# A change to a kernel

A Trainium2 kernel in Tile for eight cores. Each change is traced through the code before it is run; then its result is given, and at the end why.

## The inputs

From the reference program:

~~~python
kernel_name = 'mk_metaformer_d1_conv_nchw512_c7bd1d'
~~~

The reference program's inputs, by name, type and shape, before any split over the cores:

~~~text
x: bfloat16 [8, 512, 32, 32]
L0_conv_Wq: bfloat16 [512, 512]
L0_conv_bq: bfloat16 [512]
L0_conv_Wk: bfloat16 [512, 512]
L0_conv_bk: bfloat16 [512]
L0_conv_Wv: bfloat16 [512, 512]
L0_conv_bv: bfloat16 [512]
L0_conv_Wo: bfloat16 [512, 512]
L0_conv_bo: bfloat16 [512]
L0_ffn_Wa: bfloat16 [3, 160, 160]
L0_ffn_ba: bfloat16 [3, 160]
L0_ffn_Ws: bfloat16 [3, 160, 160]
L0_ffn_bs: bfloat16 [3, 160]
~~~

## The kernel

This version passes the check below.

~~~python
from concourse import bass, mybir
from concourse.kernels.custom_comms.operand import get_peer_info
from concourse.masks import make_identity
F32 = mybir.dt.float32
BF = mybir.dt.bfloat16
FP16 = mybir.dt.float16
I32 = mybir.dt.int32
AF = mybir.ActivationFunctionType
ALU = mybir.AluOpType
AX = mybir.AxisListType
ENG = mybir.EngineType
MAGIC = 12582912.0
RC_LO, RC_HI = 1e-25, 1e28
CORES = ("core_a", "core_b", "hbm")
CT_ORDER = [0, 2, 3, 1]
def input_shard_spec():
    return {"x": (CORES, None, None, None)}
def chip_cores(arm):
    by_rank = {}
    k = int(arm) - int(arm) % 8
    for p in range(8):
        other = type(arm)(k + p, n=512)
        by_rank[other.logical % 8] = other.pa
    return by_rank
def kernel(tc, ins, outs):
    nc = tc.nc
    with (
        tc.sbuf_pool(name="keep", bufs=1) as keep,
        tc.sbuf_pool(name="work", bufs=2) as work,
        tc.psum_pool(name="ps_s", bufs=2) as ps_s,
        tc.psum_pool(name="ps_o", bufs=2) as ps_o,
        tc.psum_pool(name="ps_m", bufs=2) as ps_m,
    ):
        every = [keep.tile([128, 7, 4, 512], BF, name=f"every{p}") for p in range(2)]
        early_cm = tc.sbuf_pool(name="early", bufs=1)
        with tc.collective(
            replica_groups=[list(range(8))], shared_outs=[e[:] for e in every], sems=6
        ) as cc:
            with tc.manual_schedule(engines={ENG.PE}):
                _body(tc, nc, ins, outs, keep, work, ps_s, ps_o, ps_m, every, cc, early_cm)
def _body(tc, nc, ins, outs, keep, work, ps_s, ps_o, ps_m, every, cc, early_cm):
    early = early_cm.__enter__()
    nc.scalar.preload_act_table_set("natural_log_exp_and_others")
    x = keep.tile([128, 4, 1024], BF, name="x")
    xd = ins["x"][0].rearrange("(t p) h w -> p t (h w)", p=128)
    for t in range(4):
        nc.sync.dma_start(out=x[:, t, :], in_=xd[:, t, :])
    wnat = {}
    for n in ("Wq", "Wk", "Wv", "Wo"):
        wnat[n] = (keep if n == "Wo" else early).tile([128, 4, 512], BF, name=f"nat{n}")
        if n == "Wo":
            continue
        nc.sync.dma_start(out=wnat[n][:], in_=ins["L0_conv_" + n][:, :].rearrange("(t p) c -> p t c", p=128))
    bq = keep.tile([128, 4], BF, name="bq")
    nc.gpsimd.dma_start(out=bq[:], in_=ins["L0_conv_bq"].rearrange("(t p) -> p t", p=128))
    brow = keep.tile([1, 2, 512], BF, name="brow")
    nc.gpsimd.dma_start(out=brow[:, 0, :], in_=ins["L0_conv_bv"].rearrange("(o c) -> o c", o=1))
    nc.gpsimd.dma_start(out=brow[:, 1, :], in_=ins["L0_conv_bo"].rearrange("(o c) -> o c", o=1))
    ident = keep.tile([128, 128], BF, name="ident")
    make_identity(nc, ident[:])
    ident16 = keep.tile([128, 128], FP16, name="ident16")
    nc.vector.tensor_copy(ident16[:], ident[:])
    mean_c = keep.tile([128, 1], BF, name="mean_c")
    nc.vector.memset(mean_c[:], 1.0 / 512)
    est_w = keep.tile([128, 128], BF, name="est_w")
    nc.vector.memset(est_w[:], -1.35 * 0.125 / 256)
    ones1 = keep.tile([1, 128], BF, name="ones1")
    nc.vector.memset(ones1[:], 1.0)
    ones_p = keep.tile([128, 1], BF, name="ones_p")
    nc.vector.memset(ones_p[:], 1.0)
    warm_src = keep.tile([128, 512], BF, name="warm_src")
    nc.vector.memset(warm_src[:], 0.0)
    def keep_warm(p, n):
        for i in range(n):
            nc.tensor.matmul(p, lhsT=warm_src[:, 0:128], rhs=warm_src[:], start=True, stop=True)
    def moments(sp, k0, n, veps, eps):
        nc.vector.tensor_tensor(out=veps, in0=sp[:, k0:k0 + n, 0], in1=sp[:, k0:k0 + n, 0], op=ALU.mult)
        nc.vector.tensor_tensor(out=veps, in0=sp[:, k0:k0 + n, 1], in1=veps, op=ALU.subtract)
        nc.vector.tensor_scalar(veps, veps, 0.0, eps, op0=ALU.max, op1=ALU.add)
    def repeat_rows(dst, rows, lo, n, width):
        for i in range(n):
            nc.tensor.matmul(dst[:, i // 4, 128 * (i % 4):128 * (i % 4) + 128],
                             lhsT=ident16[0:width, lo + i:lo + i + 1].to_broadcast([width, 128]), rhs=rows,
                             start=i % 4 == 0, stop=i % 4 == 3, skip_group_check=True)
    warm = ps_m.tile([128, 512], F32, name="warm", tag="m")
    keep_warm(warm[:], 8)
    xsq = early.tile([128, 4, 1024], BF, name="xsq")
    for t in range(4):
        nc.vector.tensor_tensor(out=xsq[:, t, :], in0=x[:, t, :], in1=x[:, t, :], op=ALU.mult)
    xn = keep.tile([128, 4, 1024], FP16, name="xn")
    sp_x = ps_o.tile([128, 8, 2], F32, name="sp_x", tag="o")
    for t in range(4):
        for w, src in enumerate((x, xsq)):
            for k in range(8):
                nc.tensor.matmul(sp_x[:, k, w:w + 1], lhsT=src[:, t, 128 * k:128 * k + 128], rhs=mean_c[:],
                                 start=t == 0 and w == 0 and k == 0, stop=t == 3 and w == 1 and k == 7, skip_group_check=True)
    mv_x = early.tile([128, 8, 2], F32, name="mv_x")
    nc.vector.tensor_copy(mv_x[:], sp_x[:])
    veps_x = early.tile([128, 8], F32, name="veps_x")
    moments(mv_x, 0, 8, veps_x[:], 1e-6)
    mr_x = early.tile([128, 16], FP16, name="mr_x")
    nc.vector.tensor_copy(mr_x[:, 0:8], mv_x[:, :, 0])
    nc.scalar.activation(veps_x[:], veps_x[:], AF.Ln)
    nc.scalar.activation(mr_x[:, 8:16], veps_x[:], AF.Exp, scale=-0.5)
    keep_warm(warm[:], 2)
    rows_ps = ps_o.tile([16, 128], FP16, name="rows_ps", tag="o")
    nc.tensor.transpose(rows_ps[:], mr_x[:], ident16[:])
    rows_x = early.tile([16, 128], FP16, name="rows_x")
    nc.vector.tensor_copy(rows_x[:], rows_ps[:])
    m_ps = ps_s.tile([128, 2, 512], F32, name="m_ps", tag="s")
    r_ps = ps_s.tile([128, 2, 512], F32, name="r_ps", tag="s")
    m16 = early.tile([128, 2, 64, 8], FP16, name="m16")
    r16 = early.tile([128, 2, 64, 8], FP16, name="r16")
    def by_par(ap):
        return ap.rearrange("p (cl par e) -> p par cl e", par=2, e=8)
    def normalize_x(par):
        for dst, src in ((m16, m_ps), (r16, r_ps)):
            nc.scalar.activation(dst[:, par], by_par(src[:].rearrange("p a b -> p (a b)"))[:, par], AF.Copy)
        for t in range(4):
            eng = nc.gpsimd if t == 3 else nc.vector
            xc = early.tile([128, 64, 8], FP16, name="xc", bufs=4)
            eng.tensor_tensor(out=xc[:], in0=by_par(x[:, t, :])[:, par], in1=m16[:, par], op=ALU.subtract)
            eng.tensor_tensor(out=xn[:, t, 512 * par:512 * par + 512].rearrange("p (a b) -> p a b", b=8), in0=xc[:], in1=r16[:, par],
                              op=ALU.mult)
    wT = {n: keep.tile([128, 4, 512], BF, name=f"t{n}") for n in ("Wq", "Wk", "Wv", "Wo")}
    def transpose_w(n, ct, on_act):
        p = ps_m.tile([128, 4, 128], BF, name="p", tag="m")
        for ot in range(4):
            nc.tensor.transpose(p[:, ot, :], wnat[n][:, ot, 128 * ct:128 * ct + 128], ident[:])
        dst = wT[n][:, ct, :].rearrange("p (a b) -> p a b", a=4)
        if on_act:
            nc.scalar.activation(dst, p[:], AF.Copy)
        else:
            nc.vector.tensor_copy(dst, p[:])
    bv_rep = keep.tile([128, 512], F32, name="bv_rep")
    bo_rep = keep.tile([128, 512], F32, name="bo_rep")
    xb = keep.tile([128, 4, 1024], BF, name="xb")
    def bias_rows(i):
        p = ps_m.tile([128, 512], F32, name="p", tag="m")
        nc.tensor.matmul(p[:], lhsT=ones1[:], rhs=brow[:, i, :], start=True, stop=True)
        nc.scalar.activation((bv_rep, bo_rep)[i][:], p[:], AF.Copy)
        if i == 1:
            for t in range(4):
                for n in range(2):
                    nc.gpsimd.tensor_tensor(out=xb[:, t, 512 * n:512 * n + 512], in0=x[:, t, 512 * n:512 * n + 512],
                                            in1=bo_rep[:], op=ALU.add)
    qT = [keep.tile([128, 2048], FP16, name=f"qT{par}") for par in range(2)]
    kT = keep.tile([128, 4096], FP16, name="kT")
    v = keep.tile([128, 8, 8, 65], BF, name="v")
    nc.gpsimd.memset(v[:, :, :, 64:65], 1.0)
    def project_q(hp, par, on_act=False):
        p = ps_m.tile([128, 512], F32, name="p", tag="m")
        for t in range(4):
            nc.tensor.matmul(p[:], lhsT=wT["Wq"][:, t, 128 * hp:128 * hp + 128], rhs=xn[:, t, 512 * par:512 * par + 512],
                             start=t == 0, stop=t == 3)
        src = p[:].rearrange("p (cl a j) -> p cl a j", a=2, j=4)
        dst = qT[par][:, 512 * hp:512 * hp + 512].rearrange("p (a cl j) -> p cl a j", a=2, j=4)
        if on_act:
            nc.scalar.activation(dst, src, AF.Identity, bias=bq[:, hp:hp + 1])
        else:
            nc.vector.tensor_scalar(dst, src, bq[:, hp:hp + 1], None, op0=ALU.add)
    def project_k(hp, n, on_act=False):
        p = ps_m.tile([128, 512], F32, name="p", tag="m")
        for t in range(4):
            nc.tensor.matmul(p[:], lhsT=wT["Wk"][:, t, 128 * hp:128 * hp + 128], rhs=xn[:, t, 512 * n:512 * n + 512],
                             start=t == 0, stop=t == 3)
        if on_act:
            nc.scalar.activation(kT[:, 1024 * hp + 512 * n:1024 * hp + 512 * n + 512], p[:], AF.Copy)
        else:
            nc.vector.tensor_copy(kT[:, 1024 * hp + 512 * n:1024 * hp + 512 * n + 512], p[:])
    def project_v(kt):
        p = ps_m.tile([128, 512], F32, name="p", tag="m")
        for t in range(4):
            nc.tensor.matmul(p[:], lhsT=xn[:, t, 128 * kt:128 * kt + 128], rhs=wT["Wv"][:, t, :], start=t == 0, stop=t == 3)
        nc.vector.tensor_tensor(out=v[:, kt, :, 0:64], in0=p[:].rearrange("p (h d) -> p h d", h=8),
                                in1=bv_rep[:].rearrange("p (h d) -> p h d", h=8), op=ALU.add)
    shift = [keep.tile([128, 1], F32, name=f"shift{h}") for h in range(4)]
    rm = [keep.tile([128, 2], BF, name=f"rm{h}") for h in range(4)]
    def estimate_a(hp):
        for h in range(2):
            rows = slice(64 * h, 64 * h + 64)
            p = ps_m.tile([128, 128], F32, name="p", tag="m")
            nc.tensor.matmul(p[:], lhsT=qT[0][rows, 512 * hp:512 * hp + 512:4], rhs=kT[rows, 1024 * hp:1024 * hp + 512:4],
                             start=True, stop=True)
            nc.vector.tensor_reduce(rm[hp][:, h:h + 1], p[:], axis=AX.X, op=ALU.max)
    def estimate_b(hp):
        p2 = ps_m.tile([128, 1], F32, name="p2", tag="m")
        for h in range(2):
            nc.tensor.matmul(p2[:], lhsT=est_w[:], rhs=rm[hp][:, h:h + 1], start=h == 0, stop=h == 1)
        nc.vector.tensor_copy(shift[hp][:], p2[:])
    oT = [keep.tile([128, 2048], BF, name=f"oT{par}") for par in range(2)]
    rc_all = keep.tile([128, 8, 8], F32, name="rc_all")
    on_of = {}
    def normalize(par, hp, h, o):
        if h == 0:
            on_of[par, hp] = work.tile([128, 2, 2, 2, 64], BF, name="on")
        on = on_of[par, hp]
        ov = o[:, 0:260].rearrange("p (t e) -> p t e", e=65)
        rc = rc_all[:, 4 * par + hp, 4 * h:4 * h + 4]
        nc.vector.reciprocal(rc, ov[:, :, 64])
        nc.vector.tensor_tensor(
            out=on[:, h].rearrange("p c j d -> p j c d"),
            in0=ov[:, :, 0:64].rearrange("p (j c) d -> p j c d", j=2),
            in1=rc.rearrange("p (j c) -> p j c", j=2).unsqueeze(3).to_broadcast([128, 2, 2, 64]),
            op=ALU.mult)
    def transpose_o(par, hp):
        on = on_of[par, hp]
        p = ps_m.tile([128, 4, 128], BF, name="p", tag="m")
        for h in range(2):
            for c in range(2):
                nc.tensor.transpose(p[:, 2 * h + c, :], on[:, h, c].rearrange("p j d -> p (j d)"), ident[:])
        nc.vector.tensor_copy(oT[par][:, 512 * hp:512 * hp + 512], p[:].rearrange("p a b -> p (a b)"))
    def scores(par, hp, kt):
        s = ps_s.tile([128, 2, 512], F32, name="s", tag="s")
        for h in range(2):
            nc.tensor.matmul(s[:, h, :], lhsT=kT[64 * h:64 * h + 64, 1024 * hp + 128 * kt:1024 * hp + 128 * kt + 128],
                             rhs=qT[par][64 * h:64 * h + 64, 512 * hp:512 * hp + 512], start=True, stop=True)
        pt = work.tile([128, 2, 512], BF, name="pt", bufs=4)
        nc.scalar.activation(pt[:], s[:], AF.Exp, bias=shift[hp][:], scale=0.125)
        return pt
    def values(o, hp, h, kt, pt):
        for t in range(4):
            nc.tensor.matmul(o[:, 65 * t:65 * t + 65], lhsT=pt[:, h, 128 * t:128 * t + 128],
                             rhs=v[:, kt, 2 * hp + h, :], start=kt == 0 and t == 0, stop=kt == 7 and t == 3,
                             skip_group_check=True)
    def attention(groups, fillers, before):
        pts = {}
        o = {}
        for i in range(len(groups) + 1):
            for f in before.get(i, ()):
                f()
            if i < len(groups):
                par, hp, kt = groups[i]
                pts[i] = [scores(par, hp, kt), scores(par, hp, kt + 1)]
            fill = list(fillers.get(i, ()))
            half = len(fill) // 2 if i < len(groups) else 0
            for f in fill[:half]:
                f()
            if i > 0:
                par, hp, kt = groups[i - 1]
                for h in range(2):
                    if kt == 0:
                        o[h] = ps_o.tile([128, 512], F32, name="o", tag="o")
                    for d in range(2):
                        values(o[h], hp, h, kt + d, pts[i - 1][d])
                    if kt == 6:
                        normalize(par, hp, h, o[h])
            for f in fill[half:]:
                f()
    flag = [keep.tile([1, 1], I32, name=f"flag{par}") for par in range(2)]
    def check_sums(par):
        rcs = rc_all[:, 4 * par:4 * par + 4, :]
        inside = work.tile([128, 4, 8], F32, name="inside")
        nc.vector.tensor_scalar(inside[:], rcs, RC_LO, RC_HI, op0=ALU.max, op1=ALU.min)
        nc.vector.tensor_tensor(out=inside[:], in0=inside[:], in1=rcs, op=ALU.is_equal)
        low = work.tile([128, 1], BF, name="low")
        nc.vector.tensor_reduce(low[:], inside[:].rearrange("p a b -> p (a b)"), axis=AX.X, op=ALU.min)
        n_ok = ps_m.tile([1, 1], F32, name="n_ok", tag="m")
        nc.tensor.matmul(n_ok[:], lhsT=low[:], rhs=ones_p[:], start=True, stop=True)
        nc.vector.tensor_scalar(flag[par][:], n_ok[:], 127.5, None, op0=ALU.is_lt)
    def attention_by_row_max(par, scratch, scratch2):
        pr, ptx = scratch[:, 0:2, :], scratch[:, 2:4, :].rearrange("p a (b c) -> p (a b) c", c=128)
        ks, qs = scratch2[:, 0:2, :].bitcast(FP16), scratch2[:, 2, 0:256].bitcast(FP16)
        vf = v[:].rearrange("p k h e -> p k (h e)")
        s = ps_s.tile([128, 2, 512], F32, name="s", tag="s")
        with tc.For_i(0, 4, 1) as hp, tc.For_i(0, 2, 1) as c:
            on = work.tile([128, 2, 2, 64], BF, name="onx", bufs=1)
            nc.vector.tensor_copy(ks, kT[:, bass.ds(hp * 1024, 1024)].rearrange("p (a b) -> p a b", a=2))
            for a in range(2):
                nc.vector.tensor_copy(qs[:, 128 * a:128 * a + 128], qT[par][:, bass.ds(hp * 512 + c * 128 + 256 * a, 128)])
            for h in range(2):
                rows = slice(64 * h, 64 * h + 64)
                for a in range(2):
                    for n in range(2):
                        nc.tensor.matmul(s[:, n, :], lhsT=qs[rows, 128 * a:128 * a + 128], rhs=ks[rows, n, :],
                                         start=True, stop=True)
                    top = work.tile([128, 1], F32, name="top")
                    nc.vector.tensor_reduce(top[:], s[:].rearrange("p a b -> p (a b)"), axis=AX.X, op=ALU.max)
                    nc.vector.tensor_scalar(top[:], top[:], -0.125, None, op0=ALU.mult)
                    nc.scalar.activation(pr, s[:], AF.Exp, bias=top[:], scale=0.125)
                    p = ps_m.tile([128, 8, 128], BF, name="p", tag="m")
                    for kt in range(8):
                        nc.tensor.transpose(p[:, kt, :], pr[:, kt // 4, 128 * (kt % 4):128 * (kt % 4) + 128], ident[:])
                    nc.vector.tensor_copy(ptx, p[:])
                    o = ps_m.tile([128, 65], F32, name="o", tag="m")
                    for kt in range(8):
                        nc.tensor.matmul(o[:], lhsT=ptx[:, kt, :], rhs=vf[:, kt, bass.ds(hp * 130 + 65 * h, 65)],
                                         start=kt == 0, stop=kt == 7)
                    rc = work.tile([128, 1], F32, name="rc")
                    nc.vector.reciprocal(rc[:], o[:, 64:65])
                    nc.vector.tensor_scalar(on[:, h, a, :], o[:, 0:64], rc[:], None, op0=ALU.mult)
            p = ps_m.tile([128, 2, 128], BF, name="p", tag="m")
            for h in range(2):
                nc.tensor.transpose(p[:, h, :], on[:, h].rearrange("p a d -> p (a d)"), ident[:])
                nc.vector.tensor_copy(oT[par][:, bass.ds(hp * 512 + c * 128 + 256 * h, 128)], p[:, h, :])
    nat1 = keep.tile([128, 3, 128], BF, name="nat1")
    nat2 = keep.tile([128, 3, 384], BF, name="nat2")
    nat3 = keep.tile([4, 384], BF, name="nat3")
    w1T = keep.tile([128, 3, 128], BF, name="w1T")
    w2T = keep.tile([128, 3, 3, 128], BF, name="w2T")
    w3T = keep.tile([128, 3, 4], BF, name="w3T")
    for tl in (nat1, nat2, nat3):
        nc.gpsimd.memset(tl[:], 0.0)
    for i, (wn, bn) in enumerate((("Wa", "ba"), ("Ws", "bs"))):
        w, b = ins["L0_ffn_" + wn], ins["L0_ffn_" + bn]
        col = lambda l, lo, hi: b[l, lo:hi].rearrange("(p o) -> p o", o=1)
        r = 256 + 32 * i
        q = nc.sync
        q.dma_start(out=nat1[:, i, 0:37], in_=w[0, 0:128, 0:37])
        q.dma_start(out=nat1[:, i, 37:38], in_=col(0, 0, 128))
        q.dma_start(out=nat1[32 * i:32 * i + 32, 2, 0:37], in_=w[0, 128:160, 0:37])
        q.dma_start(out=nat1[32 * i:32 * i + 32, 2, 37:38], in_=col(0, 128, 160))
        q.dma_start(out=nat2[:, i, 128 * i:128 * i + 128], in_=w[1, 0:128, 0:128])
        q.dma_start(out=nat2[:, i, r:r + 32], in_=w[1, 0:128, 128:160])
        q.dma_start(out=nat2[:, i, 320:321], in_=col(1, 0, 128))
        q.dma_start(out=nat2[32 * i:32 * i + 32, 2, 128 * i:128 * i + 128], in_=w[1, 128:160, 0:128])
        q.dma_start(out=nat2[32 * i:32 * i + 32, 2, r:r + 32], in_=w[1, 128:160, 128:160])
        q.dma_start(out=nat2[32 * i:32 * i + 32, 2, 320:321], in_=col(1, 128, 160))
        q.dma_start(out=nat3[2 * i:2 * i + 2, 128 * i:128 * i + 128], in_=w[2, 100:102, 0:128])
        q.dma_start(out=nat3[2 * i:2 * i + 2, r:r + 32], in_=w[2, 100:102, 128:160])
        q.dma_start(out=nat3[2 * i:2 * i + 2, 320:321], in_=col(2, 100, 102))
    nc.gpsimd.memset(nat1[64:65, 2, 37:38], 1.0)
    nc.gpsimd.memset(nat2[64:65, 2, 320:321], 1.0)
    for t in range(4):
        for a in range(2):
            nc.sync.dma_start(out=wnat["Wo"][:, t, :].rearrange("p (j a d) -> p j a d", a=2, j=4)[:, :, a],
                              in_=ins["L0_conv_Wo"][128 * t:128 * t + 128, 256 * a:256 * a + 256].rearrange("p (j d) -> p j d", j=4))
    for i in range(3):
        nc.gpsimd.tensor_copy(nat1[:, i, 64:102], nat1[:, i, 0:38])
    def ffn_weights(u):
        p = ps_m.tile([128, 3, 128], BF, name="p", tag="m")
        if u == 0:
            for i in range(3):
                nc.tensor.transpose(p[:, i, :], nat1[:, i, :], ident[:])
            nc.vector.tensor_copy(w1T[:], p[:])
        elif u < 4:
            for ot in range(3):
                nc.tensor.transpose(p[:, ot, :], nat2[:, ot, 128 * (u - 1):128 * u], ident[:])
            nc.vector.tensor_copy(w2T[:, u - 1], p[:])
        else:
            for i in range(3):
                nc.tensor.transpose(p[:, i, 0:4], nat3[:, 128 * i:128 * i + 128], ident[0:4, 0:4])
            nc.vector.tensor_copy(w3T[:], p[:, :, 0:4])
    pw = keep.tile([128, 4, 16], BF, name="pw")
    iota = keep.tile([128, 16], F32, name="iota")
    for i in range(16):
        nc.gpsimd.memset(pw[:, :, i:i + 1], 16.0 - i)
        nc.gpsimd.memset(iota[:, i:i + 1], MAGIC + i)
    def project_out(par, hp):
        p = ps_m.tile([128, 512], F32, name="p", tag="m")
        for j in range(4):
            nc.tensor.matmul(p[:], lhsT=oT[par][:, 512 * hp + j:512 * hp + 512:4], rhs=wT["Wo"][:, j, :],
                             start=j == 0, stop=j == 3)
        nc.vector.tensor_tensor(out=tt[par][:, hp, :], in0=p[:], in1=xb[:, hp, 512 * par:512 * par + 512], op=ALU.add)
        eng = nc.vector if par == 1 and hp == 3 else nc.gpsimd
        eng.tensor_tensor(out=tsq[par][:, hp, :], in0=tt[par][:, hp, :], in1=tt[par][:, hp, :], op=ALU.mult)
    st = {}
    def small_psum(par, shape, dt, name):
        if par == 1:
            return ps_o.tile(shape, dt, name=name, tag="o")
        return ps_m.tile(shape, dt, name=name, tag="m")
    def first_tile(par):
        p = ps_m.tile([128, 4, 128], BF, name="p", tag="m")
        for k in range(4):
            nc.tensor.transpose(p[:, k, :], tt[par][:, 0, 128 * k:128 * k + 128], ident[:])
        nc.vector.tensor_copy(tT[par][:], p[:])
    def token_stats(par, hps):
        if ("sp", par) not in st:
            if par == 1:
                st["sp", par] = ps_s.tile([128, 4, 2], F32, name="sp", tag="s")
            else:
                st["sp", par] = ps_m.tile([128, 4, 2], F32, name="sp", tag="m")
        sp = st["sp", par]
        for hp in hps:
            for w, src in enumerate((tt[par], tsq[par])):
                for k in range(4):
                    nc.tensor.matmul(sp[:, k, w:w + 1], lhsT=src[:, hp, 128 * k:128 * k + 128], rhs=mean_c[:],
                                     start=hp == 0 and w == 0 and k == 0, stop=hp == 3 and w == 1 and k == 3, skip_group_check=True)
    def token_norm(par):
        mv = late.tile([128, 4, 2], F32, name="mv")
        nc.vector.tensor_copy(mv[:], st["sp", par][:])
        veps = late.tile([128, 4], F32, name="veps")
        moments(mv, 0, 4, veps[:], 1e-5)
        rs = late.tile([128, 4], F32, name="rs")
        nc.scalar.activation(rs[:], veps[:], AF.Ln)
        nc.scalar.activation(rs[:], rs[:], AF.Exp, scale=-0.5)
        th = late.tile([128, 4], F32, name="th")
        nc.vector.tensor_tensor(out=th[:], in0=veps[:], in1=rs[:], op=ALU.mult)
        nc.vector.scalar_tensor_tensor(out=th[:], in0=th[:], scalar=0.5, in1=mv[:, :, 0], op0=ALU.mult, op1=ALU.add)
        rw = late.tile([128, 8], FP16, name="rw")
        nc.vector.tensor_scalar(rw[:, 0:4], rs[:], 1.0, None, op0=ALU.add)
        mr = late.tile([128, 4], F32, name="mrt")
        nc.vector.tensor_tensor(out=mr[:], in0=mv[:, :, 0], in1=rs[:], op=ALU.mult)
        nc.vector.tensor_scalar(rw[:, 4:8], mr[:], -60000.0, 60000.0, op0=ALU.max, op1=ALU.min)
        st["mv"], st["rs"], st["th"], st["rw"] = mv, rs, th, rw
    def features(par):
        mv, rs, th, t0 = st["mv"], st["rs"], st["th"], tT[par]
        wt = late.tile([128, 4, 64], BF, name="wt")
        for k in range(4):
            nc.vector.scalar_tensor_tensor(out=wt[:, k, :], in0=t0[:, k, 16:80], scalar=th[:, k:k + 1],
                                           in1=pw[:].rearrange("p g i -> p (g i)"), op0=ALU.is_gt, op1=ALU.mult)
        top = late.tile([128, 4, 4], F32, name="top4")
        nc.vector.tensor_reduce(top[:].rearrange("p k (s b) -> p k b s", b=2),
                                wt[:].rearrange("p k (b s i) -> p k b s i", b=2, i=16), axis=AX.X, op=ALU.max)
        nib = late.tile([128, 4, 4], F32, name="nib")
        nc.vector.tensor_scalar(nib[:], top[:], -1.0, 16.0, op0=ALU.mult, op1=ALU.add)
        fv = st["feat", par][:].rearrange("p k (s c) -> p k s c", s=2)
        fks = st["feat", par][:].rearrange("p k (s c) -> p (k s) c", s=2)
        pairs = "p k (s b) -> p (k s) b"
        nc.vector.scalar_tensor_tensor(out=fks[:, :, 0:2], in0=top[:].rearrange(pairs, b=2), scalar=0.0,
                                       in1=nib[:].rearrange(pairs, b=2), op0=ALU.is_gt, op1=ALU.mult)
        xv = late.tile([128, 4, 2], F32, name="xv")
        nc.vector.tensor_tensor(out=xv[:], in0=t0[:, :, 105:107], in1=mv[:, :, 0:1].to_broadcast([128, 4, 2]), op=ALU.subtract)
        nc.vector.tensor_tensor(out=fv[:, :, :, 35:37], in0=xv[:].unsqueeze(2).to_broadcast([128, 4, 2, 2]),
                                in1=rs[:].unsqueeze(2).unsqueeze(3).to_broadcast([128, 4, 2, 2]), op=ALU.mult)
    def empty_features(par):
        feat = late.tile([128, 4, 128], BF, name="feat", bufs=1)
        nc.gpsimd.memset(feat[:], 0.0)
        nc.gpsimd.memset(feat[:, :, 37:38], 1.0)
        nc.gpsimd.memset(feat[:, :, 101:102], 1.0)
        st["feat", par] = feat
    def norm_rows(par):
        p = small_psum(par, [8, 128], FP16, "p")
        nc.tensor.transpose(p[:], st["rw"][:], ident16[:])
        rows = late.tile([8, 128], FP16, name="rows")
        nc.scalar.activation(rows[:], p[:], AF.Copy)
        r1 = late.tile([128, 512], FP16, name="r1")
        mr = late.tile([128, 512], FP16, name="mr2")
        for i, dst in enumerate((r1, mr)):
            pb = ps_m.tile([128, 1, 512], F32, name="pb", tag="m")
            repeat_rows(pb, rows[:], 4 * i, 4, 8)
            nc.scalar.activation(dst[:], pb[:, 0, :], AF.Copy)
        st["r1"], st["mr"] = r1, mr
    def results(par):
        r1, mr = st["r1"], st["mr"]
        for slot, ct in enumerate(CT_ORDER):
            eng = nc.gpsimd if slot == 3 else nc.vector
            c2 = late.tile([128, 512], BF, name="c2", bufs=2)
            eng.tensor_tensor(out=c2[:], in0=tt[par][:, ct, :], in1=r1[:], op=ALU.mult)
            eng.tensor_tensor(out=fin[par][:, slot, :], in0=c2[:], in1=mr[:], op=ALU.subtract)
    def hidden(par):
        feat = st["feat", par]
        pT = small_psum(par, [128, 4, 128], BF, "pT")
        for k in range(4):
            nc.tensor.transpose(pT[:, k, :], feat[:, k, :], ident[:])
        fT = late.tile([128, 512], BF, name="fT")
        nc.vector.tensor_copy(fT[:].rearrange("p (a b) -> p a b", a=4), pT[:])
        f = late.tile([128, 4, 3], F32, name="f")
        nc.vector.tensor_tensor(out=f[:], in0=tT[par][:, :, 0:3], in1=st["th"][:].unsqueeze(2).to_broadcast([128, 4, 3]), op=ALU.is_gt)
        msk = late.tile([128, 4, 2], F32, name="msk")
        tmp = late.tile([128, 4], F32, name="tmp")
        nc.vector.tensor_tensor(out=msk[:, :, 0], in0=f[:, :, 0], in1=f[:, :, 1], op=ALU.mult)
        nc.vector.tensor_tensor(out=tmp[:], in0=f[:, :, 0], in1=msk[:, :, 0], op=ALU.subtract)
        nc.vector.tensor_tensor(out=msk[:, :, 1], in0=tmp[:], in1=f[:, :, 2], op=ALU.mult)
        act1 = late.tile([128, 4], F32, name="act1")
        nc.vector.tensor_tensor(out=act1[:], in0=msk[:, :, 0], in1=msk[:, :, 1], op=ALU.add)
        act2 = late.tile([128, 4], F32, name="act2")
        nc.vector.tensor_scalar(act2[:], act1[:], 2.0, None, op0=ALU.mult)
        yield
        h1 = late.tile([128, 3, 2, 512], BF, name="h1")
        h2 = late.tile([128, 3, 2, 512], BF, name="h2")
        def relu(dst, src, k):
            if k % 2 == 0:
                nc.scalar.activation(dst, src, AF.Relu)
            else:
                nc.vector.tensor_scalar(dst, src, 0.0, None, op0=ALU.max)
        def hid_psum(s):
            if par == 1 and s == 1:
                return ps_o.tile([128, 512], F32, name="ph", tag="o")[:]
            return ps_m.tile([128, 512], F32, name="ph", tag="m")[:]
        for o in range(3):
            ph = [hid_psum(s) for s in range(2)]
            for s in range(2):
                nc.tensor.matmul(ph[s], lhsT=w1T[64 * s:64 * s + 64, o, :], rhs=fT[64 * s:64 * s + 64, :], start=True, stop=True)
            for s in range(2):
                relu(h1[:, o, s, :], ph[s], s)
            yield
        for o in range(3):
            dts = [(0, 2), (1, 2), (0, 1, 2)][o]
            for s in range(2):
                ph = hid_psum(s)
                for d in dts:
                    nc.tensor.matmul(ph, lhsT=w2T[:, d, o, :], rhs=h1[:, d, s, :], start=d == dts[0], stop=d == dts[-1])
                relu(h2[:, o, s, :], ph, s)
                yield
        py = small_psum(par, [128, 4, 2, 4], F32, "py")
        for k in range(4):
            for s in range(2):
                for d in range(3):
                    nc.tensor.matmul(py[:, k, s, :], lhsT=h2[:, d, s, 128 * k:128 * k + 128], rhs=w3T[:, d, :],
                                     start=k == 0 and s == 0 and d == 0, stop=k == 3 and s == 1 and d == 2, skip_group_check=True)
        ya = late.tile([128, 2, 4, 2, 2], F32, name="ya")
        for n in range(2):
            nc.vector.tensor_tensor(out=ya[:, n], in0=py[:, :, :, 2 * n:2 * n + 2],
                                    in1=msk[:, :, n].unsqueeze(2).unsqueeze(3).to_broadcast([128, 4, 2, 2]), op=ALU.mult)
        y = late.tile([128, 4, 2, 2], F32, name="y")
        nc.vector.tensor_tensor(out=y[:], in0=ya[:, 0], in1=ya[:, 1], op=ALU.add)
        rr = late.tile([128, 4, 2], F32, name="rr")
        nc.vector.tensor_scalar(rr[:], y[:, :, :, 0], 0.0, 15.0, op0=ALU.max, op1=ALU.min)
        rm_ = late.tile([128, 4, 2], F32, name="rm_")
        nc.vector.tensor_scalar(rm_[:], rr[:], MAGIC, None, op0=ALU.add)
        oh = late.tile([128, 4, 33], BF, name="oh")
        eq = late.tile([128, 4, 2, 16], F32, name="eq")
        nc.vector.tensor_tensor(out=eq[:], in0=rm_[:].unsqueeze(3).to_broadcast([128, 4, 2, 16]),
                                in1=iota[:].unsqueeze(1).unsqueeze(1).to_broadcast([128, 4, 2, 16]), op=ALU.is_equal)
        nc.vector.tensor_tensor(out=oh[:, :, 0:32], in0=eq[:].rearrange("p k s i -> p k (s i)"),
                                in1=act2[:].unsqueeze(2).to_broadcast([128, 4, 32]), op=ALU.mult)
        nc.vector.scalar_tensor_tensor(out=oh[:, :, 32], in0=y[:, :, 1, 1], scalar=0.5, in1=act1[:], op0=ALU.is_gt, op1=ALU.mult)
        yield
        pO = small_psum(par, [33, 4, 128], BF, "pO")
        for k in range(4):
            nc.tensor.transpose(pO[:, k, :], oh[:, k, :], ident[:])
        f1 = fin[par][0:33, 3, :]
        nc.vector.tensor_tensor(out=f1, in0=pO[:].rearrange("p a b -> p (a b)"), in1=f1, op=ALU.add)
    out_d = outs[0].rearrange("b (t p) h w -> p b t (h w)", p=128)
    PIECES = [[(0, 2, 0, 128)], [(2, 3, 0, 128), (3, 4, 33, 128)], [(3, 4, 0, 33)]]
    def send(par, parts):
        for arm in tc.SwitchCoreId([ENG.Pool, ENG.SP]):
            r = arm.logical % 8
            cores = chip_cores(arm)
            if r == 0 and par == 0 and 0 in parts:
                cc.wait_entry_barrier(synchronizes=[e[:] for e in every])
            for part in parts:
                sem = cc.sems[3 * par + part]
                if r != 0:
                    info = get_peer_info(arm.pa, cores[0])
                    for lo, hi, p0, p1 in PIECES[part]:
                        cc.remote_dma(every[par][p0:p1, r - 1, lo:hi, :], fin[par][p0:p1, lo:hi, :], remote_sem=sem,
                                      pid=info.peer_pid, routing_id=info.peer_routing_id, dma_engine_mask=info.peer_dma_mask)
                    continue
                cols = slice(512 * par, 512 * par + 512)
                for lo, hi, p0, p1 in PIECES[part]:
                    for slot in range(lo, hi):
                        nc.sync.dma_start(out=out_d[p0:p1, 0, CT_ORDER[slot], cols], in_=fin[par][p0:p1, slot, :])
                n_sem = sum(bin(get_peer_info(cores[q], arm.pa).peer_dma_mask).count("1") for q in range(1, 8))
                cc.wait_inc(sem, n_sem * len(PIECES[part]), acquire=[every[par][p0:p1, :, lo:hi, :] for lo, hi, p0, p1 in PIECES[part]])
                for lo, hi, p0, p1 in PIECES[part]:
                    for slot in range(lo, hi):
                        nc.sync.dma_start(out=out_d[p0:p1, 1:8, CT_ORDER[slot], cols], in_=every[par][p0:p1, :, slot, :])
    def later(f, *args):
        return lambda: f(*args)
    def add(i, *f):
        fillers[i].append(later(*f))
    def mend(par):
        again = nc.values_load(flag[par][:], min_val=0, max_val=1)
        with tc.If(again == 1):
            attention_by_row_max(par, tsq[1], tt[1])
            if par == 1:
                for hp in range(4):
                    project_out(1, hp)
                first_tile(1)
                token_stats(1, range(4))
    repeat_rows(m_ps, rows_x[:], 0, 8, 16)
    repeat_rows(r_ps, rows_x[:], 8, 8, 16)
    normalize_x(0)
    for ct in range(4):
        transpose_w("Wq", ct, ct > 1)
    for ct in range(4):
        transpose_w("Wk", ct, True)
    keep_warm(warm[:], 2)
    project_k(0, 0, True)
    project_q(0, 0, True)
    normalize_x(1)
    bias_rows(0)
    for ct in range(4):
        transpose_w("Wv", ct, True)
    estimate_a(0)
    project_v(0)
    estimate_b(0)
    project_v(1)
    early_cm.__exit__(None, None, None)
    late_cm = tc.sbuf_pool(name="late", bufs=1, reuse_waits="tile")
    late = late_cm.__enter__()
    tt = [late.tile([128, 4, 512], BF, name=f"t{par}") for par in range(2)]
    tsq = [late.tile([128, 4, 512], BF, name=f"tsq{par}") for par in range(2)]
    fin = [late.tile([128, 4, 512], BF, name=f"fin{par}") for par in range(2)]
    tT = [late.tile([128, 4, 128], BF, name=f"tT{par}") for par in range(2)]
    groups = [(par, hp, kt) for par in range(2) for hp in range(4) for kt in range(0, 8, 2)]
    fillers = {i: [] for i in range(len(groups) + 1)}
    add(0, project_v, 2)
    add(0, project_v, 3)
    add(0, project_k, 0, 1)
    add(1, project_v, 4)
    add(1, project_v, 5)
    add(2, project_v, 6)
    add(2, project_v, 7)
    add(2, project_q, 1, 0)
    add(3, project_k, 1, 0)
    add(3, estimate_a, 1)
    add(3, estimate_b, 1)
    add(4, project_k, 1, 1)
    add(4, bias_rows, 1)
    for hp in (2, 3):
        g = 4 * hp - 4
        add(g + 1, project_q, hp, 0)
        add(g + 2, project_k, hp, 0)
        add(g + 3, estimate_a, hp)
        add(g + 3, estimate_b, hp)
        add(g + 4, project_k, hp, 1)
    add(13, project_q, 0, 1)
    for j in range(4):
        add(11 + j, transpose_w, "Wo", j, False)
    for u in range(5):
        add(13 + u // 2, ffn_weights, u)
    for par in range(2):
        for hp in range(4):
            g = 16 * par + 4 * hp + 5
            if g <= len(groups):
                fillers[g].insert(0, later(transpose_o, par, hp))
    add(17, check_sums, 0)
    before = {18: [later(mend, 0)]}
    add(17, project_q, 1, 1)
    add(18, project_out, 0, 0)
    add(18, project_out, 0, 1)
    add(19, project_out, 0, 2)
    add(19, project_out, 0, 3)
    add(20, first_tile, 0)
    add(20, empty_features, 0)
    add(20, token_stats, 0, range(4))
    add(20, token_norm, 0)
    add(20, project_q, 2, 1)
    add(21, features, 0)
    add(21, norm_rows, 0)
    add(21, results, 0)
    hid0 = hidden(0)
    step0 = lambda: next(hid0, None)
    for g in (22, 23, 24, 24, 25, 25, 26, 27, 27, 28, 29, 30):
        add(g, step0)
    add(22, project_out, 1, 0)
    add(23, project_q, 3, 1)
    add(24, send, 0, (0, 1))
    add(26, project_out, 1, 1)
    add(28, first_tile, 1)
    add(30, empty_features, 1)
    add(30, project_out, 1, 2)
    add(31, send, 0, (2,))
    add(32, token_stats, 1, range(3))
    attention(groups, fillers, before)
    transpose_o(1, 3)
    project_out(1, 3)
    check_sums(1)
    token_stats(1, (3,))
    mend(1)
    token_norm(1)
    features(1)
    norm_rows(1)
    results(1)
    for _ in hidden(1):
        pass
    send(1, (0, 1, 2))
    late_cm.__exit__(None, None, None)
~~~

## The check

Each version is built for the chip and then run in the instruction-level simulator with its race detector on. The run must end, and the outputs must be finite and agree with the reference within bounds. A version can fail by a data race, a semaphore race, a deadlock, NaN or inf, wrong values, a read of memory that it has not written, or a refusal by the build. The simulator fills memory that was never written with NaN and refuses most reads of bytes that still belong to an earlier tile. Tile gives a tile its slot at its first write; tiles of one tag take their slots in the order in which the code first writes them, while other ready work may be reordered; a deadlock over slots is found when the kernel is built.

## Change 1, to the kernel above

~~~diff
--- before.py
+++ after.py
@@ -68,6 +68,19 @@
     nc.vector.memset(ones1[:], 1.0)
     ones_p = keep.tile([128, 1], BF, name="ones_p")
     nc.vector.memset(ones_p[:], 1.0)
+    wT = {n: keep.tile([128, 4, 512], BF, name=f"t{n}") for n in ("Wq", "Wk", "Wv", "Wo")}
+    def transpose_w(n, ct, on_act):
+        if n != "Wo" and ct % 2 == 1:
+            p = ps_o.tile([128, 4, 128], BF, name="p", tag="o")
+        else:
+            p = ps_m.tile([128, 4, 128], BF, name="p", tag="m")
+        for ot in range(4):
+            nc.tensor.transpose(p[:, ot, :], wnat[n][:, ot, 128 * ct:128 * ct + 128], ident[:])
+        dst = wT[n][:, ct, :].rearrange("p (a b) -> p a b", a=4)
+        if on_act:
+            nc.scalar.activation(dst, p[:], AF.Copy)
+        else:
+            nc.vector.tensor_copy(dst, p[:])
     warm_src = keep.tile([128, 512], BF, name="warm_src")
     nc.vector.memset(warm_src[:], 0.0)
     def keep_warm(p, n):
@@ -82,8 +95,9 @@
             nc.tensor.matmul(dst[:, i // 4, 128 * (i % 4):128 * (i % 4) + 128],
                              lhsT=ident16[0:width, lo + i:lo + i + 1].to_broadcast([width, 128]), rhs=rows,
                              start=i % 4 == 0, stop=i % 4 == 3, skip_group_check=True)
-    warm = ps_m.tile([128, 512], F32, name="warm", tag="m")
-    keep_warm(warm[:], 8)
+    m_ps = ps_s.tile([128, 2, 512], F32, name="m_ps", tag="s")
+    r_ps = ps_s.tile([128, 2, 512], F32, name="r_ps", tag="s")
+    keep_warm(r_ps[:, 0, :], 6)
     xsq = early.tile([128, 4, 1024], BF, name="xsq")
     for t in range(4):
         nc.vector.tensor_tensor(out=xsq[:, t, :], in0=x[:, t, :], in1=x[:, t, :], op=ALU.mult)
@@ -94,6 +108,8 @@
             for k in range(8):
                 nc.tensor.matmul(sp_x[:, k, w:w + 1], lhsT=src[:, t, 128 * k:128 * k + 128], rhs=mean_c[:],
                                  start=t == 0 and w == 0 and k == 0, stop=t == 3 and w == 1 and k == 7, skip_group_check=True)
+        if t < 3:
+            keep_warm(r_ps[:, 0, :], 2)
     mv_x = early.tile([128, 8, 2], F32, name="mv_x")
     nc.vector.tensor_copy(mv_x[:], sp_x[:])
     veps_x = early.tile([128, 8], F32, name="veps_x")
@@ -102,13 +118,12 @@
     nc.vector.tensor_copy(mr_x[:, 0:8], mv_x[:, :, 0])
     nc.scalar.activation(veps_x[:], veps_x[:], AF.Ln)
     nc.scalar.activation(mr_x[:, 8:16], veps_x[:], AF.Exp, scale=-0.5)
-    keep_warm(warm[:], 2)
+    for ct in range(2):
+        transpose_w("Wq", ct, False)
     rows_ps = ps_o.tile([16, 128], FP16, name="rows_ps", tag="o")
     nc.tensor.transpose(rows_ps[:], mr_x[:], ident16[:])
     rows_x = early.tile([16, 128], FP16, name="rows_x")
     nc.vector.tensor_copy(rows_x[:], rows_ps[:])
-    m_ps = ps_s.tile([128, 2, 512], F32, name="m_ps", tag="s")
-    r_ps = ps_s.tile([128, 2, 512], F32, name="r_ps", tag="s")
     m16 = early.tile([128, 2, 64, 8], FP16, name="m16")
     r16 = early.tile([128, 2, 64, 8], FP16, name="r16")
     def by_par(ap):
@@ -122,16 +137,6 @@
             eng.tensor_tensor(out=xc[:], in0=by_par(x[:, t, :])[:, par], in1=m16[:, par], op=ALU.subtract)
             eng.tensor_tensor(out=xn[:, t, 512 * par:512 * par + 512].rearrange("p (a b) -> p a b", b=8), in0=xc[:], in1=r16[:, par],
                               op=ALU.mult)
-    wT = {n: keep.tile([128, 4, 512], BF, name=f"t{n}") for n in ("Wq", "Wk", "Wv", "Wo")}
-    def transpose_w(n, ct, on_act):
-        p = ps_m.tile([128, 4, 128], BF, name="p", tag="m")
-        for ot in range(4):
-            nc.tensor.transpose(p[:, ot, :], wnat[n][:, ot, 128 * ct:128 * ct + 128], ident[:])
-        dst = wT[n][:, ct, :].rearrange("p (a b) -> p a b", a=4)
-        if on_act:
-            nc.scalar.activation(dst, p[:], AF.Copy)
-        else:
-            nc.vector.tensor_copy(dst, p[:])
     bv_rep = keep.tile([128, 512], F32, name="bv_rep")
     bo_rep = keep.tile([128, 512], F32, name="bo_rep")
     xb = keep.tile([128, 4, 1024], BF, name="xb")
@@ -260,20 +265,18 @@
         nc.vector.tensor_scalar(flag[par][:], n_ok[:], 127.5, None, op0=ALU.is_lt)
     def attention_by_row_max(par, scratch, scratch2):
         pr, ptx = scratch[:, 0:2, :], scratch[:, 2:4, :].rearrange("p a (b c) -> p (a b) c", c=128)
-        ks, qs = scratch2[:, 0:2, :].bitcast(FP16), scratch2[:, 2, 0:256].bitcast(FP16)
+        ks, qs = scratch2[:, 0:2, :].bitcast(FP16), scratch2[:, 2, 0:128].bitcast(FP16)
         vf = v[:].rearrange("p k h e -> p k (h e)")
-        s = ps_s.tile([128, 2, 512], F32, name="s", tag="s")
+        s = st["idle"] if par == 1 else ps_s.tile([128, 2, 512], F32, name="s", tag="s")
         with tc.For_i(0, 4, 1) as hp, tc.For_i(0, 2, 1) as c:
-            on = work.tile([128, 2, 2, 64], BF, name="onx", bufs=1)
+            on = work.tile([128, 2, 128], BF, name="onx", bufs=1)
             nc.vector.tensor_copy(ks, kT[:, bass.ds(hp * 1024, 1024)].rearrange("p (a b) -> p a b", a=2))
-            for a in range(2):
-                nc.vector.tensor_copy(qs[:, 128 * a:128 * a + 128], qT[par][:, bass.ds(hp * 512 + c * 128 + 256 * a, 128)])
-            for h in range(2):
-                rows = slice(64 * h, 64 * h + 64)
-                for a in range(2):
+            with tc.For_i(0, 2, 1) as a:
+                nc.vector.tensor_copy(qs, qT[par][:, bass.ds(hp * 512 + c * 128 + a * 256, 128)])
+                for h in range(2):
+                    rows = slice(64 * h, 64 * h + 64)
                     for n in range(2):
-                        nc.tensor.matmul(s[:, n, :], lhsT=qs[rows, 128 * a:128 * a + 128], rhs=ks[rows, n, :],
-                                         start=True, stop=True)
+                        nc.tensor.matmul(s[:, n, :], lhsT=qs[rows, :], rhs=ks[rows, n, :], start=True, stop=True)
                     top = work.tile([128, 1], F32, name="top")
                     nc.vector.tensor_reduce(top[:], s[:].rearrange("p a b -> p (a b)"), axis=AX.X, op=ALU.max)
                     nc.vector.tensor_scalar(top[:], top[:], -0.125, None, op0=ALU.mult)
@@ -288,10 +291,10 @@
                                          start=kt == 0, stop=kt == 7)
                     rc = work.tile([128, 1], F32, name="rc")
                     nc.vector.reciprocal(rc[:], o[:, 64:65])
-                    nc.vector.tensor_scalar(on[:, h, a, :], o[:, 0:64], rc[:], None, op0=ALU.mult)
+                    nc.vector.tensor_scalar(on[:, h, bass.ds(a * 64, 64)], o[:, 0:64], rc[:], None, op0=ALU.mult)
             p = ps_m.tile([128, 2, 128], BF, name="p", tag="m")
             for h in range(2):
-                nc.tensor.transpose(p[:, h, :], on[:, h].rearrange("p a d -> p (a d)"), ident[:])
+                nc.tensor.transpose(p[:, h, :], on[:, h, :], ident[:])
                 nc.vector.tensor_copy(oT[par][:, bass.ds(hp * 512 + c * 128 + 256 * h, 128)], p[:, h, :])
     nat1 = keep.tile([128, 3, 128], BF, name="nat1")
     nat2 = keep.tile([128, 3, 384], BF, name="nat2")
@@ -325,8 +328,9 @@
         for a in range(2):
             nc.sync.dma_start(out=wnat["Wo"][:, t, :].rearrange("p (j a d) -> p j a d", a=2, j=4)[:, :, a],
                               in_=ins["L0_conv_Wo"][128 * t:128 * t + 128, 256 * a:256 * a + 256].rearrange("p (j d) -> p j d", j=4))
-    for i in range(3):
-        nc.gpsimd.tensor_copy(nat1[:, i, 64:102], nat1[:, i, 0:38])
+    def double_nat1():
+        for i in range(3):
+            nc.gpsimd.tensor_copy(nat1[:, i, 64:102], nat1[:, i, 0:38])
     def ffn_weights(u):
         p = ps_m.tile([128, 3, 128], BF, name="p", tag="m")
         if u == 0:
@@ -552,18 +556,17 @@
                 token_stats(1, range(4))
     repeat_rows(m_ps, rows_x[:], 0, 8, 16)
     repeat_rows(r_ps, rows_x[:], 8, 8, 16)
+    for ct in range(2, 4):
+        transpose_w("Wq", ct, True)
     normalize_x(0)
     for ct in range(4):
-        transpose_w("Wq", ct, ct > 1)
+        transpose_w("Wk", ct, True)
     for ct in range(4):
-        transpose_w("Wk", ct, True)
-    keep_warm(warm[:], 2)
+        transpose_w("Wv", ct, True)
     project_k(0, 0, True)
-    project_q(0, 0, True)
+    project_q(0, 0, False)
     normalize_x(1)
     bias_rows(0)
-    for ct in range(4):
-        transpose_w("Wv", ct, True)
     estimate_a(0)
     project_v(0)
     estimate_b(0)
@@ -590,6 +593,7 @@
     add(3, estimate_b, 1)
     add(4, project_k, 1, 1)
     add(4, bias_rows, 1)
+    add(6, double_nat1)
     for hp in (2, 3):
         g = 4 * hp - 4
         add(g + 1, project_q, hp, 0)
@@ -636,16 +640,25 @@
     add(31, send, 0, (2,))
     add(32, token_stats, 1, range(3))
     attention(groups, fillers, before)
+    st["idle"] = ps_s.tile([128, 2, 512], F32, name="idle", tag="s")
+    idle = st["idle"][:, 0, :]
     transpose_o(1, 3)
+    keep_warm(idle, 2)
     project_out(1, 3)
     check_sums(1)
+    keep_warm(idle, 3)
     token_stats(1, (3,))
     mend(1)
+    keep_warm(idle, 6)
     token_norm(1)
     features(1)
     norm_rows(1)
+    keep_warm(idle, 3)
     results(1)
-    for _ in hidden(1):
+    hid1 = hidden(1)
+    next(hid1)
+    keep_warm(idle, 2)
+    for _ in hid1:
         pass
     send(1, (0, 1, 2))
     late_cm.__exit__(None, None, None)
~~~

### Trace

1. The diff, in order.
 - `wT` and `transpose_w` move up. Odd `ct` of Wq/Wk/Wv now uses `ps_o` tag "o"; the rest stay on "m".
 - The tile `warm` (tag "m") is gone. `m_ps` and `r_ps` (tag "s") are made earlier, and `keep_warm` writes `r_ps[:, 0, :]` 6 times, then 2 times after t=0, 1, 2 of the `sp_x` sums.
 - Wq 0 and 1 are transposed before `rows_ps`; the second warm-up is removed.
 - `attention_by_row_max`: `qs` is 128 wide, `a` becomes a `For_i`, `on` is [128,2,128], and `s` is `st["idle"]` for par 1.
 - `double_nat1` is deferred to filler 6.
 - The preamble is reordered: Wq 2,3 before `normalize_x(0)`, Wv before `project_k`, and `project_q(0, 0, False)`.
 - The tail adds tile `idle` (tag "s"), warm-ups, and `next(hid1)`.

2. Names and first reads. `transpose_w` uses `wnat`, `ident`, `ps_o`, `ps_m` and `wT`, all defined above it. `make_identity(nc, ident[:])` and the Wq, Wk, Wv DMAs precede the first call. `m_ps` and `r_ps` exist before `normalize_x` closes over them. No reference to `warm` as a tile remains: every call of `keep_warm` passes `r_ps[:, 0, :]` or `idle`. `warm_src` is zeroed before the first call. Nothing is left undefined.

3. PSUM space. Tag "s" is 2 × 4 KiB (4 banks), "o" is 2 banks, "m" is 2 banks: 8 in all. The transposed weight tile is 128×4 bf16, 1 KiB per partition, which fits the existing 2 KiB slot of "o". The total is unchanged.

4. Tag "s" at the start. First writes go `r_ps` (warm-up), then `m_ps` (first `repeat_rows`), so they take the two slots in that order. Does something need a third before they are freed? The next "s" tile is in `scores(0, 0, 0)`, after `normalize_x(1)`. The frees are the four ScalarE copies in `normalize_x(0)` and `(1)`, which depend only on `repeat_rows`, hence on `rows_x`. PE order has both `repeat_rows` long before `scores`. No cycle forms.

5. Warm-up data in `r_ps` bank 0. `keep_warm` sets written-bits on 512 columns. `repeat_rows(r_ps, ...)` then runs i=0 with `start=True` on columns 0–127: per the Trainium skill's PSUM page this clears bits over the whole bank in the quadrants written, all four here. i=1, 2, 3 write columns 128–511 without start, find clear bits and overwrite. i=4 starts bank 1, and i=7 closes it. Warm-up zeros do not leak, and would add 0 anyway. The `sp_x` group is open during the interleaved warm-ups, but sits in an "o" bank, and a start clears only its own bank. The sums survive.

6. Tag "o" by hand. `sp_x` slot 0, Wq1 slot 1, `rows_ps` slot 0 after the copy into `mv_x`, Wq3 slot 1 after the Wq1 copy, Wk1 after the `rows_x` copy, Wk3 after Wq3's copy, Wv1, Wv3, then `o[0]` and `o[1]` of attention. Could `rows_ps` block something it needs? It needs `mr_x`, which comes from `mv_x` on VectorE and ScalarE, with no later PE work. `sp_x` is released by the very copy that feeds it. Each weight tile waits only for a copy of an earlier transpose. During attention `transpose_w` is called only for "Wo", and `n != "Wo"` sends it to "m", so the long-held `o` tiles are not contended.

7. Tag "m" in the preamble: Wq0, Wq2, Wk0, Wk2, Wv0, Wv2, then `project_k`. Each is drained by one copy. Removing `warm` frees a slot sooner.

8. Reordered consumers. `project_k(0, 0)` needs xn par 0 and all Wk: both are earlier. `project_v(0)` needs Wv and `bv_rep`: Wv is now earlier, `bias_rows(0)` still before it. All reads of `wnat["Wv"]`, an `early` tile, precede `early_cm.__exit__`. `project_q` on VectorE uses a [P,1] bf16 scalar with a PSUM source, the form `project_q(1, 0)` also uses; the Vector page allows a pointer scalar at its own dtype, and only one tensor comes from PSUM.

9. `double_nat1`. Its sources are the memsets, the DMAs into columns 0–37 and the 1.0 at [64:65, 2, 37:38], all earlier. Its reader is `ffn_weights(0)` in filler 13. `fillers[6]` is `[double_nat1, project_k(2, 0)]`, half = 1, so it runs at trip 6. Copied columns 64–101 are present before the transpose.

10. Fallback loop indices. `qs = scratch2[:, 2, 0:128].bitcast(FP16)` is [128,128]. The q slice at hp=0, c=0, a=0 starts at 0; at hp=3, c=1, a=1 at 1536+128+256=1920, ending at 2048, the width of `qT`. `on[:, h, bass.ds(a * 64, 64)]` covers 0–63 then 64–127, the same layout as the old [h, a, d]; `on[:, h, :]` is read after the inner loop, when both halves are written. Is the first write of `on` inside an inner loop, with its read outside, a problem? `tt[1]`, used as scratch by `mend(0)`, is likewise first written inside loops and used after them. The overwrite of `qs` by a=1 against a=0's matmuls is ordered by the loop's back-edge barrier. Three nested loops use more registers; nothing printed gives a limit.

11. The tail. Filler 32 writes `sp` (slot of "s"); `idle` then takes the other after the last `Exp`. In `mend(1)` a new "s" tile would find both slots held, but `s = st["idle"] if par == 1` reuses `idle`. For par 0 the conditional does not look up the missing key. Inside, both `s[:, 0, :]` and `s[:, 1, :]` are written before `tensor_reduce` reads the tile, so the unwritten second bank is never read. No later "s" tile is requested; `small_psum` and `hid_psum` use "o" and "m". Warm-ups after `mend` write `idle` behind tracked readers.

12. Open groups in the tail: `sp` runs hp 0–2, then hp 3, with warm-ups between. `idle` is in another slot, so its starts clear other banks. `hid1` yields once after the masks, a warm-up follows, and the `for` consumes the rest; no step is lost or doubled.

13. Weighing. No data, slot or order fault was found. The riskiest new access is `idle` held across `mend(1)` with `sp` in the other slot; `s = st["idle"] if par == 1` closes it. Residual doubt lies with the third nested `For_i`. The forecast is that the version passes.

Verdict before the run: it passes the check (chance of passing: 86 in 100).

### Result

The version passed the check.

## Why change 1 passed

A near version deadlocked:

~~~text
concourse.bass_interp.DeadlockException: Deadlock detected!
Tile s_4829 (needed by I-4828, BassTileConditionalBlock from kernel.py::550) is waiting for a slot of tag 's' (without tag= or offset=, a tile's tag is its name) of pool 'ps_s' (bufs=2); all of that tag's slots are held by idle_4779, sp_4754.
If the tiles on a line above must be live at the same time, raise bufs= for their tag or give some of them another tag.
Core 0, ins I-4996, InstMatmult from kernel.py::88 deadlocked waiting for instruction I-4828, BassTileConditionalBlock from kernel.py::550 to start in instruction I-4996
[cut]
~~~

From that version to this one:

~~~diff
--- before.py
+++ after.py
@@ -268,5 +268,5 @@
         ks, qs = scratch2[:, 0:2, :].bitcast(FP16), scratch2[:, 2, 0:128].bitcast(FP16)
         vf = v[:].rearrange("p k h e -> p k (h e)")
-        s = ps_s.tile([128, 2, 512], F32, name="s", tag="s")
+        s = st["idle"] if par == 1 else ps_s.tile([128, 2, 512], F32, name="s", tag="s")
         with tc.For_i(0, 4, 1) as hp, tc.For_i(0, 2, 1) as c:
             on = work.tile([128, 2, 128], BF, name="onx", bufs=1)
@@ -564,5 +564,4 @@
     for ct in range(4):
         transpose_w("Wv", ct, True)
-    keep_warm(r_ps[:, 1, :], 2)
     project_k(0, 0, True)
     project_q(0, 0, False)
@@ -642,21 +641,22 @@
     add(32, token_stats, 1, range(3))
     attention(groups, fillers, before)
-    idle = ps_s.tile([128, 512], F32, name="idle", tag="s")
+    st["idle"] = ps_s.tile([128, 2, 512], F32, name="idle", tag="s")
+    idle = st["idle"][:, 0, :]
     transpose_o(1, 3)
-    keep_warm(idle[:], 2)
+    keep_warm(idle, 2)
     project_out(1, 3)
     check_sums(1)
-    keep_warm(idle[:], 3)
+    keep_warm(idle, 3)
     token_stats(1, (3,))
     mend(1)
-    keep_warm(idle[:], 6)
+    keep_warm(idle, 6)
     token_norm(1)
     features(1)
     norm_rows(1)
-    keep_warm(idle[:], 3)
+    keep_warm(idle, 3)
     results(1)
     hid1 = hidden(1)
     next(hid1)
-    keep_warm(idle[:], 2)
+    keep_warm(idle, 2)
     for _ in hid1:
         pass
~~~

The tightest place is tag "s" in the tail. `ps_s` has `bufs=2`. `sp` takes one slot at filler 32 and is read only in `token_norm(1)`, after `mend(1)`. `idle` takes the other slot and is written again after `mend(1)` by `keep_warm(idle, 6)`. So both slots are held across the conditional, and a third "s" tile first written inside it could never get one.

The near version asked for exactly that: `s = ps_s.tile(...)` without a condition. Its message says so: `s_4829`, needed by the `BassTileConditionalBlock` I-4828, waits for a slot held by `idle_4779, sp_4754`, and the matmul I-4996 waits for that block.

Here `s = st["idle"] if par == 1` makes `mend(1)` reuse the tile already held. `idle` grew from [128, 512] to [128, 2, 512], so `s[:, n, :]` has both banks, each written before `tensor_reduce` reads them. The kernel before the change had no `idle`, so `mend(1)` found a free slot beside `sp`. The diff also drops `keep_warm(r_ps[:, 1, :], 2)`, which plays no part in the deadlock. It wrote zeros over bank 1 of `r_ps` after `normalize_x(0)` and before `normalize_x(1)` reads that bank, so it was a separate fault of values in the near version, which the message does not report.

The deciding rule, from the message, is that a tag with `bufs=2` cannot hold three tiles live at once. The near version's deadlock was found while building, so no program of it reached a chip; this version passed in the simulator, and no run of it on a chip is shown.

The trace in hindsight. The forecast was right. Step 11 decided it: it counted `sp` and `idle` as holding both slots of tag "s" across `mend(1)` and named `s = st["idle"] if par == 1` as the closing line, the very place where the near version deadlocked. The recounts agree: four PSUM banks for "s", a q slice that ends at 1920 + 128 = 2048, and `fillers[6]` as `[double_nat1, project_k(2, 0)]` with half 1. Step 10 closed the inner-loop write of `on` partly by analogy and left the register limit for three nested `For_i` open; the pass settles that the build accepts it.

To carry over. When a tail gains a long-lived tile in a tag with two slots, count every tile of that tag that stays live across a conditional, and check that code inside the conditional asks for no more slots of it than those tiles leave free.
